# A change to a kernel

A Trainium2 kernel in raw Bass. Each change is traced through the code before it is run; then its result is given, and at the end why.

## The inputs

From the reference program:

~~~python
kernel_name = 'mk_xattn_ffn_d1_seqx_r2_228e2e'
~~~

The reference program's inputs, by name, type and shape:

~~~text
x: float32 [8, 1024, 1024]
ctx_2048: float32 [8, 64, 1024]
mask_BxS2_bk0: bool [8, 64]
L0_ffn_weight: float32 [1024, 1024]
L0_ffn_lora_A: float32 [8, 16, 1024]
L0_ffn_lora_B: float32 [8, 1024, 16]
L0_ffn_router_w: float32 [8, 1024]
~~~

## The kernel

This version passes the check below.

~~~python
import concourse.bass as bass
from concourse import mybir
from contextlib import ExitStack
def xattn_lora_moe_kernel(
    nc: bass.Bass,
    x_in: bass.AP,
    xT_in: bass.AP,
    ctx_in: bass.AP,
    mask_in: bass.AP,
    wT_in: bass.AP,
    bT_in: bass.AP,
    out: bass.AP,
):
    f32 = mybir.dt.float32
    f32r = mybir.dt.float32r
    u8 = mybir.dt.uint8
    u32 = mybir.dt.uint32
    ALU = mybir.AluOpType
    ACT = mybir.ActivationFunctionType
    AX = mybir.AxisListType
    P = 128
    NT, _, D = x_in.shape
    NB, M, _ = ctx_in.shape
    ER, O = bT_in.shape
    WC = wT_in.shape[2]
    LR = WC - O
    E = LR - ER
    R = ER // E
    C = D // P
    HC = C // 2
    H = 512
    TPB = NT // NB
    T2 = 2 * P
    XS = 4
    EPS = 1e-5
    SCALING = 2.0
    SCALE = float(D) ** -0.5
    MASKED = 1e30
    assert D == 2 * H and O == 2 * H and M * 2 == P and ER == P and TPB % XS == 0
    SIDE = WC // 6 * 2
    W0 = O - 2 * SIDE
    GROUPS = [(0, W0 + LR), (W0 + LR, SIDE), (W0 + LR + SIDE, SIDE)]
    OUTS = [(0, W0), (W0, SIDE), (W0 + SIDE, SIDE)]
    G = len(GROUPS)
    def count(tile, per, more=0):
        b, j = tile
        return b * (TPB * per) + (j * per + more)
    def after(tile, n):
        return (tile[0], tile[1] + n)
    def exists(tile):
        return not isinstance(tile[0], int) or tile[0] * TPB + tile[1] < NT
    def slot(tile):
        return tile[1] % XS
    def pairs(tile, per, more=0):
        b, j = tile
        return b * (TPB // 2 * per) + (j // 2 * per + more)
    stack = ExitStack()
    with stack:
        def sb(name, shape, dt=f32):
            return stack.enter_context(nc.sbuf_tensor(name, shape, dt))
        def ps(name, shape):
            return stack.enter_context(nc.psum_tensor(name, shape, f32))
        def sem(name):
            return stack.enter_context(nc.semaphore(name))
        w_hi = sb("w_hi", [P, C, WC], f32r)
        w_lo = sb("w_lo", [P, C, WC], f32r)
        b_hi = sb("b_hi", [P, O], f32r)
        b_lo = sb("b_lo", [P, O], f32r)
        w_raw = [sb(f"w_raw{i}", [P, C, GROUPS[0][1]]) for i in range(2)]
        b_raw = sb("b_raw", [P, O])
        ctxT = sb("ctxT", [P, C, 2 * M], f32r)
        ctx_hi = sb("ctx_hi", [P, D], f32r)
        ctx_lo = sb("ctx_lo", [P, D], f32r)
        ctx_raw = sb("ctx_raw", [P, D])
        ctx_centred = sb("ctx_centred", [P, D])
        ctx_stats = sb("ctx_stats", [P, 12])
        ctx_mean_var = sb("ctx_mean_var", [P, 2])
        mask_raw = sb("mask_raw", [P, M], u8)
        mask_f = sb("mask_f", [P, M])
        mask_bias = sb("mask_bias", [P, M])
        any_valid = sb("any_valid", [P, 1])
        x = sb("x", [P, XS, D])
        xn2 = sb("xn2", [P, D])
        xT_raw = sb("xT_raw", [P, 2, C, T2])
        xT_hi = sb("xT_hi", [P, C, T2], f32r)
        xT_lo = sb("xT_lo", [P, C, T2], f32r)
        sT = sb("sT", [P, T2])
        xT2_hi = sb("xT2_hi", [P, 2, C, P], f32r)
        xT2_lo = sb("xT2_lo", [P, 2, C, P], f32r)
        ident = sb("ident", [P, P])
        iota8 = sb("iota8", [P, E])
        neg_half = sb("neg_half", [P, 1])
        stats1 = sb("stats1", [P, 12])
        mean_var1 = sb("mean_var1", [P, 2])
        var_eps1 = sb("var_eps1", [P, 1])
        rstd1 = sb("rstd1", [P, 1])
        stats2 = sb("stats2", [P, 12])
        mean_var2 = sb("mean_var2", [P, 2])
        var_eps2 = sb("var_eps2", [P, 1])
        rstd2 = sb("rstd2", [P, 1])
        s_part = sb("s_part", [P, M])
        s_all = sb("s_all", [P, M])
        neg_max = sb("neg_max", [P, 1])
        e_all = sb("e_all", [P, M])
        e_split = sb("e_split", [P, 2 * M], f32r)
        e_sum = sb("e_sum", [P, 1])
        e_inv = sb("e_inv", [P, 1])
        e_scale = sb("e_scale", [P, 1])
        eT = sb("eT", [P, P], f32r)
        top8 = sb("top8", [P, 8])
        top8_at = sb("top8_at", [P, 8], u32)
        top2_at = sb("top2_at", [P, 2])
        gate_num = sb("gate_num", [P, 2])
        gate_den = sb("gate_den", [P, 1])
        gate_inv = sb("gate_inv", [P, 1])
        gate = sb("gate", [P, 2])
        gate_a = sb("gate_a", [P, E])
        gate_b = sb("gate_b", [P, E])
        w_dense = sb("w_dense", [P, E])
        h = sb("h", [P, ER])
        hT_hi = sb("hT_hi", [P, P], f32r)
        hT_lo = sb("hT_lo", [P, P], f32r)
        base_ps = [ps(f"base_ps{g}", [P, H]) for g in range(G)]
        s_ps = ps("s_ps", [P, H])
        ro_ps = ps("ro_ps", [P, D])
        tp_ps = ps("tp_ps", [P, D])
        st_ps = ro_ps[:, 0:2 * M]
        et_ps = ro_ps[:, H:H + P]
        lr_ps = base_ps[0][:, W0:W0 + LR]
        def half(t, i):
            return t[:, i * H:(i + 1) * H]
        def chunks(t, i):
            return t[:, i * HC:(i + 1) * HC, :].rearrange("p c n -> p (c n)")
        def both_rows(t, i):
            return half(t, i).rearrange("p (c k m) -> p c k m", c=HC, k=2)[:, :, 0, :]
        def w_columns(t, g):
            c0, n = GROUPS[g]
            return t[:, :, c0:c0 + n]
        x_loaded = [sem(f"x_loaded{s}") for s in range(XS)]
        stored = [sem(f"stored{s}") for s in range(XS)]
        xT_loaded = [sem(f"xT_loaded{i}") for i in range(2)]
        ctx_loaded = [sem(f"ctx_loaded{i}") for i in range(3)]
        w_loaded = [sem(f"w_loaded{g}") for g in range(G)]
        b_loaded = sem("b_loaded")
        constants_ready = sem("constants_ready")
        ident_zeroed = sem("ident_zeroed")
        waits_alone = sem("waits_alone")
        w_hi_done = sem("w_hi_done")
        w_split = sem("w_split")
        b_hi_done = sem("b_hi_done")
        b_split = sem("b_split")
        ctx_step = sem("ctx_step")
        ctxT_done = sem("ctxT_done")
        ctxT_hi_done = sem("ctxT_hi_done")
        ctxT_split = sem("ctxT_split")
        ctx_hi_done = sem("ctx_hi_done")
        ctx_split = sem("ctx_split")
        mask_step = sem("mask_step")
        ln1_step = sem("ln1_step")
        rstd1_done = sem("rstd1_done")
        xT_hi_done = sem("xT_hi_done")
        xT_split = sem("xT_split")
        sT_done = sem("sT_done")
        sT_copied = sem("sT_copied")
        scores_done = sem("scores_done")
        softmax_step = sem("softmax_step")
        exp_done = sem("exp_done")
        e_split_done = sem("e_split_done")
        eT_done = sem("eT_done")
        eT_copied = sem("eT_copied")
        readout_done = sem("readout_done")
        x1_done = sem("x1_done")
        ln2_step = sem("ln2_step")
        rstd2_done = sem("rstd2_done")
        xn2_done = sem("xn2_done")
        x2T_done = sem("x2T_done")
        x2T_hi_done = sem("x2T_hi_done")
        x2T_split = sem("x2T_split")
        lr_done = sem("lr_done")
        router_step = sem("router_step")
        gate_exp_done = sem("gate_exp_done")
        h_done = sem("h_done")
        hT_done = sem("hT_done")
        hT_hi_done = sem("hT_hi_done")
        hT_split = sem("hT_split")
        base_done = sem("base_done")
        FREE = G
        out_done = sem("out_done")
        block = stack.enter_context(nc.Block())
        @block.sync
        def _(sp):
            def load_x(tile):
                b, j = tile
                sp.dma_start(x[:, slot(tile), :], x_in[b * TPB + j]).then_inc(x_loaded[slot(tile)], 16)
            def load_xT(tile):
                b, j = tile
                k = j // 2 % 2
                sp.dma_start(xT_raw[:, k], xT_in[b * (TPB // 2) + j // 2]).then_inc(xT_loaded[k], 16)
            def load_ctx(b):
                sp.dma_start(ctx_raw[0:M, :], ctx_in[b]).then_inc(ctx_loaded[0], 16)
                sp.dma_start(ctx_raw[M:P, :], ctx_in[b]).then_inc(ctx_loaded[1], 16)
                sp.dma_start(mask_raw[:, :], mask_in[b].partition_broadcast(P)).then_inc(ctx_loaded[2], 16)
            def load_w(g):
                c0, n = GROUPS[g]
                sp.dma_start(w_raw[g % 2][:, :, 0:n], wT_in[:, :, c0:c0 + n]).then_inc(w_loaded[g], 16)
            load_ctx(0)
            load_xT((0, 0))
            load_x((0, 0))
            load_w(0)
            load_w(1)
            load_x((0, 1))
            sp.dma_start(b_raw[:, :], bT_in).then_inc(b_loaded, 16)
            sp.wait_ge(w_split, 1)
            load_w(2)
            load_xT((0, 2))
            for j in range(2, XS):
                load_x((0, j))
            def step(tile):
                b, j = tile
                sp.wait_ge(out_done, count(tile, G, FREE + G))
                sp.dma_start(out[b * TPB + j], x[:, slot(tile), :]).then_inc(stored[slot(tile)], 16)
                if j % 2 == 0 and exists(after(tile, 4)):
                    sp.wait_ge(xT_split, pairs(tile, 1, 2))
                    load_xT(after(tile, 4))
                if exists(after(tile, XS)):
                    sp.wait_ge(stored[slot(tile)], b * (16 * TPB // XS) + 16 * (j // XS + 1))
                    load_x(after(tile, XS))
                if j == 0 and exists((b, TPB)):
                    sp.wait_ge(ctx_split, b + 1)
                    sp.wait_ge(mask_step, b * 3 + 3)
                    load_ctx(b + 1)
            with sp.Fori(0, NB - 1) as b:
                for j in range(TPB):
                    step((b, j))
            for j in range(TPB):
                step((NB - 1, j))
            for s in range(XS):
                sp.wait_ge(stored[s], 16 * NT // XS)
        @block.gpsimd
        def _(pool):
            pool.memset(ident[:, :], 0.0).then_inc(ident_zeroed, 1)
            pool.wait_ge(ident_zeroed, 1)
            pool.affine_select(out=ident[:, :], in_=ident[:, :], compare_op=ALU.not_equal, fill=1.0,
                               base=0, pattern=[[-1, P]], channel_multiplier=1).then_inc(constants_ready, 1)
            for e in range(E):
                pool.memset(iota8[:, e:e + 1], float(e)).then_inc(constants_ready, 1)
            pool.memset(gate_num[:, 0:1], 1.0).then_inc(constants_ready, 1)
            pool.memset(neg_half[:, :], -0.5).then_inc(constants_ready, 1)
            pool.wait_ge(constants_ready, E + 3)
            def rstd(tile, var_eps, out_, steps, done):
                pool.wait_ge(steps, count(tile, 4, 4))
                pool.tensor_tensor(out_[:, :], var_eps[:, :], neg_half[:, :], ALU.pow).then_inc(done, 1)
            def norm1(tile):
                rstd(tile, var_eps1, rstd1, ln1_step, rstd1_done)
            def norm2(tile):
                rstd(tile, var_eps2, rstd2, ln2_step, rstd2_done)
            def step(tile):
                if exists(after(tile, 2)):
                    norm1(after(tile, 2))
                if exists(after(tile, 1)):
                    norm2(after(tile, 1))
            norm1((0, 0))
            norm1((0, 1))
            norm2((0, 0))
            with pool.Fori(0, NB - 1) as b:
                for j in range(TPB):
                    step((b, j))
            for j in range(TPB):
                step((NB - 1, j))
        @block.scalar
        def _(act):
            def ctxT_high(b):
                for i in range(2):
                    act.wait_ge(ctxT_done, b * 2 + i + 1)
                    act.copy(ctxT[:, i * HC:(i + 1) * HC, 0:M], both_rows(tp_ps, i)).then_inc(ctxT_hi_done, 1)
            def ctx_high(b):
                act.wait_ge(ctx_loaded[0], b * 16 + 16)
                act.wait_ge(ctx_loaded[1], b * 16 + 16)
                act.wait_ge(readout_done, count((b, 0), 2))
                act.copy(ctx_hi[:, :], ctx_raw[:, :]).then_inc(ctx_hi_done, 1)
            def xT_high(tile):
                b, j = tile
                k = j // 2 % 2
                act.wait_ge(xT_loaded[k], b * (16 * TPB // 4) + 16 * (j // 4 + 1))
                act.wait_ge(sT_done, pairs(tile, 1))
                act.copy(xT_hi[:, :, :], xT_raw[:, k]).then_inc(xT_hi_done, 1)
            def sT_copy(tile):
                act.wait_ge(sT_done, pairs(tile, 1, 1))
                act.wait_ge(scores_done, count(tile, 1))
                act.copy(sT[:, :], s_ps[:, 0:T2]).then_inc(sT_copied, 1)
            def softmax_exp(tile):
                act.wait_ge(softmax_step, count(tile, 5, 3))
                act.wait_ge(e_split_done, count(tile, 1))
                act.wait_ge(x1_done, count(tile, 2))
                act.wait_ge(eT_done, count(tile, 1))
                act.activation(e_all[:, :], s_all[:, :], ACT.Exp, bias=neg_max[:, :],
                               accum_out=e_sum[:, :]).then_inc(exp_done, 1)
                act.activation(e_split[:, 0:M], s_all[:, :], ACT.Exp, bias=neg_max[:, :]).then_inc(exp_done, 1)
            def eT_copy(tile):
                act.wait_ge(eT_done, count(tile, 1, 1))
                act.wait_ge(readout_done, count(tile, 2))
                act.copy(eT[:, :], et_ps).then_inc(eT_copied, 1)
            def x2T_high(tile):
                for i in range(2):
                    act.wait_ge(x2T_done, count(tile, 2, i + 1))
                    act.copy(chunks(xT2_hi[:, tile[1] % 2], i), half(tp_ps, i)).then_inc(x2T_hi_done, 1)
            def gate_exp(tile):
                act.wait_ge(router_step, count(tile, 9, 1))
                act.activation(gate_num[:, 1:2], top8[:, 0:1], ACT.Exp, bias=top8[:, 1:2],
                               scale=-1.0).then_inc(gate_exp_done, 1)
            def hT_high(tile):
                act.wait_ge(hT_done, count(tile, 1, 1))
                act.copy(hT_hi[:, :], s_ps[:, 0:P]).then_inc(hT_hi_done, 1)
            def w_high(g):
                n = GROUPS[g][1]
                act.wait_ge(w_loaded[g], 16)
                act.copy(w_columns(w_hi, g), w_raw[g % 2][:, :, 0:n]).then_inc(w_hi_done, 1)
            def step(tile):
                b, j = tile
                nxt, nxt2 = after(tile, 1), after(tile, 2)
                if exists(nxt):
                    softmax_exp(nxt)
                if j % 2 == 0 and exists(nxt2):
                    xT_high(nxt2)
                if exists(nxt):
                    eT_copy(nxt)
                gate_exp(tile)
                if j == TPB - 3 and exists((b, TPB)):
                    ctxT_high(b + 1)
                hT_high(tile)
                if exists(nxt):
                    x2T_high(nxt)
                if j % 2 == 0 and exists(nxt2):
                    sT_copy(nxt2)
                if j == TPB - 2 and exists((b, TPB)):
                    ctx_high(b + 1)
            act.wait_ge(constants_ready, E + 3)
            ctx_high(0)
            xT_high((0, 0))
            ctxT_high(0)
            sT_copy((0, 0))
            w_high(0)
            softmax_exp((0, 0))
            eT_copy((0, 0))
            w_high(1)
            x2T_high((0, 0))
            act.wait_ge(b_loaded, 16)
            act.copy(b_hi[:, :], b_raw[:, :]).then_inc(b_hi_done, 1)
            w_high(2)
            with act.Fori(0, NB - 1) as b:
                for j in range(TPB):
                    step((b, j))
            for j in range(TPB):
                step((NB - 1, j))
        @block.vector
        def _(dve):
            def mask(b):
                dve.wait_ge(ctx_loaded[2], b * 16 + 16)
                dve.tensor_copy(mask_f[:, :], mask_raw[:, :]).then_inc(mask_step, 1)
                dve.wait_ge(mask_step, b * 3 + 1)
                dve.tensor_scalar(mask_bias[:, :], mask_f[:, :], -1.0, MASKED, ALU.add, ALU.mult)\
                   .then_inc(mask_step, 1)
                dve.reduce_max(any_valid[:, :], mask_f[:, :], AX.X).then_inc(mask_step, 1)
            def ctx_centre(b):
                dve.wait_ge(ctx_loaded[0], b * 16 + 16)
                dve.wait_ge(ctx_loaded[1], b * 16 + 16)
                for i in range(2):
                    dve.bn_stats(ctx_stats[:, 6 * i:6 * i + 6], half(ctx_raw, i)).then_inc(ctx_step, 1)
                dve.wait_ge(ctx_step, b * 4 + 2)
                dve.sem_inc(waits_alone, 1)
                dve.bn_aggr(ctx_mean_var[:, :], ctx_stats[:, :]).then_inc(ctx_step, 1)
                dve.wait_ge(ctx_step, b * 4 + 3)
                dve.tensor_scalar(ctx_centred[:, :], ctx_raw[:, :], ctx_mean_var[:, 0:1], None, ALU.subtract)\
                   .then_inc(ctx_step, 1)
            def ctxT_low(b):
                for i in range(2):
                    c = slice(i * HC, (i + 1) * HC)
                    dve.wait_ge(ctxT_hi_done, b * 2 + i + 1)
                    dve.tensor_tensor(ctxT[:, c, M:2 * M], both_rows(tp_ps, i), ctxT[:, c, 0:M].bitcast(f32),
                                      ALU.subtract).then_inc(ctxT_split, 1)
            def ctx_low(b):
                dve.wait_ge(ctx_hi_done, b + 1)
                dve.tensor_tensor(ctx_lo[:, :], ctx_raw[:, :], ctx_hi[:, :].bitcast(f32),
                                  ALU.subtract).then_inc(ctx_split, 1)
            def norm_stats(tile, stats, mean_var, var_eps, steps, times):
                for i in range(2):
                    dve.bn_stats(stats[:, 6 * i:6 * i + 6], half(x[:, slot(tile), :], i)).then_inc(steps, 1)
                dve.wait_ge(steps, count(tile, 4, 2))
                dve.sem_inc(waits_alone, 1)
                dve.bn_aggr(mean_var[:, :], stats[:, :]).then_inc(steps, 1)
                dve.wait_ge(steps, count(tile, 4, 3))
                dve.tensor_scalar(var_eps[:, :], mean_var[:, 1:2], EPS, times, ALU.add, ALU.mult).then_inc(steps, 1)
            def norm1_stats(tile):
                b, j = tile
                dve.wait_ge(x_loaded[slot(tile)], b * (16 * TPB // XS) + 16 * (j // XS + 1))
                norm_stats(tile, stats1, mean_var1, var_eps1, ln1_step, SCALE ** -2)
            def xT_low(tile):
                dve.wait_ge(xT_hi_done, pairs(tile, 1, 1))
                dve.tensor_tensor(xT_lo[:, :, :], xT_raw[:, tile[1] // 2 % 2], xT_hi[:, :, :].bitcast(f32),
                                  ALU.subtract).then_inc(xT_split, 1)
            def softmax_scores(tile):
                b, j = tile
                if j % TPB == 0:
                    dve.wait_ge(mask_step, b * 3 + (j // TPB * 3 + 3))
                dve.wait_ge(rstd1_done, count(tile, 1, 1))
                dve.wait_ge(scores_done, count(tile, 1, 1))
                dve.scalar_tensor_tensor(out=s_part[:, :], in0=st_ps[:, M:2 * M], scalar=rstd1[:, :],
                                         in1=mask_bias[:, :], op0=ALU.mult, op1=ALU.add).then_inc(softmax_step, 1)
                dve.wait_ge(softmax_step, count(tile, 5, 1))
                dve.scalar_tensor_tensor(out=s_all[:, :], in0=st_ps[:, 0:M], scalar=rstd1[:, :],
                                         in1=s_part[:, :], op0=ALU.mult, op1=ALU.add).then_inc(softmax_step, 1)
                dve.wait_ge(softmax_step, count(tile, 5, 2))
                dve.tensor_reduce(out=neg_max[:, :], in_=s_all[:, :], axis=AX.X, op=ALU.max,
                                  negate=True).then_inc(softmax_step, 1)
            def softmax_split(tile):
                dve.wait_ge(exp_done, count(tile, 2, 2))
                dve.tensor_tensor(e_split[:, M:2 * M], e_all[:, :], e_split[:, 0:M].bitcast(f32),
                                  ALU.subtract).then_inc(e_split_done, 1)
                dve.reciprocal(e_inv[:, :], e_sum[:, :]).then_inc(softmax_step, 1)
                dve.wait_ge(softmax_step, count(tile, 5, 4))
                dve.tensor_tensor(e_scale[:, :], e_inv[:, :], any_valid[:, :], ALU.mult).then_inc(softmax_step, 1)
            def add_readout(tile):
                dve.wait_ge(softmax_step, count(tile, 5, 5))
                for i in range(2):
                    xh = half(x[:, slot(tile), :], i)
                    dve.wait_ge(readout_done, count(tile, 2, i + 1))
                    dve.scalar_tensor_tensor(out=xh, in0=half(ro_ps, i), scalar=e_scale[:, :], in1=xh,
                                             op0=ALU.mult, op1=ALU.add).then_inc(x1_done, 1)
            def norm2_stats(tile):
                dve.wait_ge(x1_done, count(tile, 2, 2))
                norm_stats(tile, stats2, mean_var2, var_eps2, ln2_step, 1.0)
            def norm2(tile):
                dve.wait_ge(rstd2_done, count(tile, 1, 1))
                dve.wait_ge(x2T_done, count(tile, 2))
                dve.tensor_scalar(xn2[:, :], x[:, slot(tile), :], mean_var2[:, 0:1], rstd2[:, :],
                                  ALU.subtract, ALU.mult).then_inc(xn2_done, 1)
            def x2T_low(tile):
                k = tile[1] % 2
                for i in range(2):
                    dve.wait_ge(x2T_hi_done, count(tile, 2, i + 1))
                    dve.tensor_tensor(chunks(xT2_lo[:, k], i), half(tp_ps, i), chunks(xT2_hi[:, k], i).bitcast(f32),
                                      ALU.subtract).then_inc(x2T_split, 1)
            def router_top(tile):
                logits = lr_ps[:, ER:LR]
                dve.wait_ge(lr_done, count(tile, 1, 1))
                dve.sem_inc(waits_alone, 1)
                dve.max(top8[:, :], logits).then_inc(router_step, 1)
                dve.wait_ge(router_step, count(tile, 9, 1))
                dve.sem_inc(waits_alone, 1)
                dve.max_index(top8_at[:, :], top8[:, :], logits).then_inc(router_step, 1)
                dve.wait_ge(router_step, count(tile, 9, 2))
                dve.tensor_copy(top2_at[:, :], top8_at[:, 0:2]).then_inc(router_step, 1)
            def router_gate(tile):
                dve.wait_ge(gate_exp_done, count(tile, 1, 1))
                dve.tensor_scalar_add(gate_den[:, :], gate_num[:, 1:2], 1.0).then_inc(router_step, 1)
                dve.wait_ge(router_step, count(tile, 9, 4))
                dve.reciprocal(gate_inv[:, :], gate_den[:, :]).then_inc(router_step, 1)
                dve.wait_ge(router_step, count(tile, 9, 5))
                dve.tensor_scalar(gate[:, :], gate_num[:, :], gate_inv[:, :], SCALING, ALU.mult, ALU.mult)\
                   .then_inc(router_step, 1)
                dve.wait_ge(router_step, count(tile, 9, 6))
                dve.tensor_scalar(gate_a[:, :], iota8[:, :], top2_at[:, 0:1], gate[:, 0:1], ALU.is_equal, ALU.mult)\
                   .then_inc(router_step, 1)
                dve.tensor_scalar(gate_b[:, :], iota8[:, :], top2_at[:, 1:2], gate[:, 1:2], ALU.is_equal, ALU.mult)\
                   .then_inc(router_step, 1)
                dve.wait_ge(router_step, count(tile, 9, 8))
                dve.tensor_tensor(w_dense[:, :], gate_a[:, :], gate_b[:, :], ALU.add).then_inc(router_step, 1)
                dve.wait_ge(router_step, count(tile, 9, 9))
                dve.tensor_tensor(h[:, :].rearrange("p (e r) -> p e r", r=R),
                                  lr_ps[:, 0:ER].rearrange("p (e r) -> p e r", r=R),
                                  w_dense[:, :].unsqueeze(2).to_broadcast([P, E, R]),
                                  ALU.mult).then_inc(h_done, 1)
            def hT_low(tile):
                dve.wait_ge(hT_hi_done, count(tile, 1, 1))
                dve.tensor_tensor(hT_lo[:, :], s_ps[:, 0:P], hT_hi[:, :].bitcast(f32),
                                  ALU.subtract).then_inc(hT_split, 1)
            def add_base(tile, g):
                o0, n = OUTS[g]
                xg = x[:, slot(tile), o0:o0 + n]
                dve.wait_ge(base_done, count(tile, G, g + 1))
                dve.tensor_tensor(xg, base_ps[g][:, 0:n], xg, ALU.add).then_inc(out_done, 1)
            def w_low(g):
                dve.wait_ge(w_hi_done, g + 1)
                dve.tensor_tensor(w_columns(w_lo, g), w_raw[g % 2][:, :, 0:GROUPS[g][1]],
                                  w_columns(w_hi, g).bitcast(f32), ALU.subtract).then_inc(w_split, 1)
            def step(tile):
                b, j = tile
                nxt, nxt2 = after(tile, 1), after(tile, 2)
                if exists(nxt):
                    softmax_scores(nxt)
                    softmax_split(nxt)
                if exists(nxt2):
                    norm1_stats(nxt2)
                if j % 2 == 0 and exists(nxt2):
                    xT_low(nxt2)
                router_top(tile)
                router_gate(tile)
                if j == TPB - 3 and exists((b, TPB)):
                    ctxT_low(b + 1)
                if exists(nxt):
                    add_readout(nxt)
                    norm2_stats(nxt)
                hT_low(tile)
                if exists(nxt):
                    norm2(nxt)
                if j == TPB - 4 and exists((b, TPB)):
                    ctx_centre(b + 1)
                if exists(nxt):
                    x2T_low(nxt)
                if j == TPB - 2 and exists((b, TPB)):
                    ctx_low(b + 1)
                    mask(b + 1)
                for g in range(G):
                    add_base(tile, g)
            dve.sem_inc(out_done, FREE)
            dve.wait_ge(constants_ready, E + 3)
            ctx_centre(0)
            mask(0)
            ctx_low(0)
            xT_low((0, 0))
            ctxT_low(0)
            norm1_stats((0, 0))
            softmax_scores((0, 0))
            softmax_split((0, 0))
            w_low(0)
            norm1_stats((0, 1))
            add_readout((0, 0))
            norm2_stats((0, 0))
            norm2((0, 0))
            w_low(1)
            x2T_low((0, 0))
            dve.wait_ge(b_hi_done, 1)
            dve.tensor_tensor(b_lo[:, :], b_raw[:, :], b_hi[:, :].bitcast(f32), ALU.subtract).then_inc(b_split, 1)
            w_low(2)
            with dve.Fori(0, NB - 1) as b:
                for j in range(TPB):
                    step((b, j))
            for j in range(TPB):
                step((NB - 1, j))
        @block.tensor
        def _(pe):
            def three(out_, a_hi, a_lo, w_h, w_l, start, stop, again=False):
                pe.matmul(out_, a_hi, w_h, start=start, stop=False, skip_group_check=again)
                pe.matmul(out_, a_hi, w_l, start=False, stop=False, skip_group_check=again)
                return pe.matmul(out_, a_lo, w_h, start=False, stop=stop, skip_group_check=again)
            def transposes(ps_, src, done):
                for c in range(C):
                    mm = pe.transpose(ps_[:, c * P:(c + 1) * P], src[:, c * P:(c + 1) * P], ident[:, :])
                    if c % HC == HC - 1:
                        mm.then_inc(done, 1)
            def ctx_transposes(b):
                pe.wait_ge(ctx_step, b * 4 + 4)
                transposes(tp_ps, ctx_centred, ctxT_done)
            def pair_scores(tile):
                b, j = tile
                if j % TPB == 0:
                    pe.wait_ge(ctxT_split, b * 2 + (j // TPB * 2 + 2))
                pe.wait_ge(xT_split, pairs(tile, 1, 1))
                for c in range(C):
                    pe.matmul(s_ps[:, 0:T2], ctxT[:, c, :], xT_hi[:, c, :], start=(c == 0), stop=False)
                    mm = pe.matmul(s_ps[:, 0:T2], ctxT[:, c, :], xT_lo[:, c, :], start=False, stop=(c == C - 1))
                mm.then_inc(sT_done, 1)
            def scores(tile):
                k = tile[1] % 2
                pe.wait_ge(sT_copied, pairs(tile, 1, 1))
                pe.wait_ge(x1_done, count(tile, 2))
                pe.transpose(st_ps, sT[:, k * P:(k + 1) * P], ident[:, :]).then_inc(scores_done, 1)
            def e_transpose(tile):
                pe.wait_ge(e_split_done, count(tile, 1, 1))
                pe.transpose(et_ps, e_split[:, :].bitcast(f32), ident[:, :]).then_inc(eT_done, 1)
            def readout(tile):
                b, j = tile
                if j % TPB == 0:
                    pe.wait_ge(ctx_split, b + j // TPB + 1)
                pe.wait_ge(eT_copied, count(tile, 1, 1))
                for i in range(2):
                    pe.matmul(half(ro_ps, i), eT[:, :], half(ctx_hi, i), start=True, stop=False)
                    pe.matmul(half(ro_ps, i), eT[:, :], half(ctx_lo, i), start=False, stop=True)\
                      .then_inc(readout_done, 1)
            def x2_transposes(tile):
                pe.wait_ge(xn2_done, count(tile, 1, 1))
                pe.wait_ge(x2T_split, count(tile, 2))
                transposes(tp_ps, xn2, x2T_done)
            def base(tile, g, chunks_):
                k = tile[1] % 2
                ps_ = base_ps[g][:, 0:GROUPS[g][1]]
                if chunks_[0] == 0:
                    if tile[1] == 0:
                        pe.wait_ge(w_split, g + 1)
                    pe.wait_ge(out_done, count(tile, G, g + 1))
                for c in chunks_:
                    mm = three(ps_, xT2_hi[:, k, c, :], xT2_lo[:, k, c, :], w_columns(w_hi, g)[:, c, :],
                               w_columns(w_lo, g)[:, c, :], c == 0, g == 0 and c == C - 1)
                if g == 0 and c == C - 1:
                    mm.then_inc(lr_done, 1)
            def h_transpose(tile):
                pe.wait_ge(h_done, count(tile, 1, 1))
                pe.transpose(s_ps[:, 0:P], h[:, :], ident[:, :]).then_inc(hT_done, 1)
            def lora_second(tile, g):
                o0, n = OUTS[g]
                if tile[1] == 0:
                    pe.wait_ge(b_split, 1)
                pe.wait_ge(hT_split, count(tile, 1, 1))
                three(base_ps[g][:, 0:n], hT_hi[:, :], hT_lo[:, :], b_hi[:, o0:o0 + n], b_lo[:, o0:o0 + n],
                      False, True, again=(g == 0)).then_inc(base_done, 1)
            def step(tile):
                b, j = tile
                nxt, nxt2 = after(tile, 1), after(tile, 2)
                if exists(nxt):
                    scores(nxt)
                pe.wait_ge(x2T_split, count(tile, 2, 2))
                base(tile, 0, range(C))
                if exists(nxt):
                    e_transpose(nxt)
                base(tile, 1, range(3))
                if j == TPB - 3 and exists((b, TPB)):
                    ctx_transposes(b + 1)
                if exists(nxt):
                    readout(nxt)
                base(tile, 1, range(3, C))
                base(tile, 2, range(4))
                h_transpose(tile)
                if exists(nxt):
                    if j == TPB - 3 and exists((b, TPB)):
                        pe.wait_ge(ctxT_split, b * 2 + 4)
                    x2_transposes(nxt)
                lora_second(tile, 0)
                lora_second(tile, 1)
                if j % 2 == 0 and exists(nxt2):
                    pair_scores(nxt2)
                base(tile, 2, range(4, C))
                lora_second(tile, 2)
            pe.wait_ge(constants_ready, E + 3)
            ctx_transposes(0)
            pair_scores((0, 0))
            scores((0, 0))
            e_transpose((0, 0))
            readout((0, 0))
            pe.wait_ge(ctxT_split, 2)
            x2_transposes((0, 0))
            with pe.Fori(0, NB - 1) as b:
                for j in range(TPB):
                    step((b, j))
            for j in range(TPB):
                step((NB - 1, j))
def kernel(x, ctx_2048, mask_BxS2_bk0, L0_ffn_weight, L0_ffn_lora_A, L0_ffn_lora_B, L0_ffn_router_w):
    import numpy as np
    import concourse.bacc as bacc
    from concourse import mybir as mb
    from concourse.bass_utils import run_bass_kernel_spmd
    P = 128
    def by_contraction(a):
        n, d = a.shape
        return np.ascontiguousarray(a.T.reshape(d // P, P, n).transpose(1, 0, 2))
    x, ctx, mask = np.asarray(x), np.asarray(ctx_2048), np.asarray(mask_BxS2_bk0)
    weight, lora_a, lora_b, router = (
        np.asarray(a) for a in (L0_ffn_weight, L0_ffn_lora_A, L0_ffn_lora_B, L0_ffn_router_w))
    B, S, D = x.shape
    E, R, _ = lora_a.shape
    O = weight.shape[0]
    w0 = O - 2 * ((O + E * R + E) // 6 * 2)
    arrays = {
        "x": np.ascontiguousarray(x.reshape(B * S // P, P, D)),
        "xT": np.stack([by_contraction(rows) for rows in x.reshape(B * S // (2 * P), 2 * P, D)]),
        "ctx": np.ascontiguousarray(ctx),
        "mask": np.ascontiguousarray(mask),
        "wT": by_contraction(np.concatenate([weight[:w0], lora_a.reshape(E * R, D), router, weight[w0:]])),
        "bT": np.ascontiguousarray(lora_b.transpose(0, 2, 1).reshape(E * R, O)),
    }
    nc = bacc.Bacc("TRN2", target_bir_lowering=False, num_devices=1)
    args = [nc.dram_tensor(f"in_{n}", a.shape, mb.dt.from_np(a.dtype), kind="ExternalInput").ap()
            for n, a in arrays.items()]
    out = nc.dram_tensor("out", (B * S // P, P, O), mb.dt.float32, kind="ExternalOutput").ap()
    xattn_lora_moe_kernel(nc, *args, out)
    r = run_bass_kernel_spmd(nc, [{f"in_{n}": a for n, a in arrays.items()}], core_ids=[0])
    return r.results[0]["out"].reshape(B, S, O)
~~~

## The check

Each version is built for the chip and then run in the instruction-level simulator with its race detector on. The run must end, and the outputs must be finite and agree with the reference within bounds. A version can fail by a data race, a semaphore race, a deadlock, NaN or inf, wrong values, a read of memory that it has not written, or a refusal by the build. The simulator fills memory that was never written with NaN and refuses most reads of bytes that still belong to an earlier tile.

## Change 1, to the kernel above

~~~diff
--- before.py
+++ after.py
@@ -133,6 +133,8 @@
             return t[:, i * HC:(i + 1) * HC, :].rearrange("p c n -> p (c n)")
         def both_rows(t, i):
             return half(t, i).rearrange("p (c k m) -> p c k m", c=HC, k=2)[:, :, 0, :]
+        def c_half(t, i):
+            return t[:, i * HC:(i + 1) * HC, :]
         def w_columns(t, g):
             c0, n = GROUPS[g]
             return t[:, :, c0:c0 + n]
@@ -220,7 +222,7 @@
                 sp.wait_ge(out_done, count(tile, G, FREE + G))
                 sp.dma_start(out[b * TPB + j], x[:, slot(tile), :]).then_inc(stored[slot(tile)], 16)
                 if j % 2 == 0 and exists(after(tile, 4)):
-                    sp.wait_ge(xT_split, pairs(tile, 1, 2))
+                    sp.wait_ge(xT_split, pairs(tile, 2, 4))
                     load_xT(after(tile, 4))
                 if exists(after(tile, XS)):
                     sp.wait_ge(stored[slot(tile)], b * (16 * TPB // XS) + 16 * (j // XS + 1))
@@ -278,12 +280,12 @@
                 act.wait_ge(ctx_loaded[1], b * 16 + 16)
                 act.wait_ge(readout_done, count((b, 0), 2))
                 act.copy(ctx_hi[:, :], ctx_raw[:, :]).then_inc(ctx_hi_done, 1)
-            def xT_high(tile):
+            def xT_high(tile, i):
                 b, j = tile
                 k = j // 2 % 2
                 act.wait_ge(xT_loaded[k], b * (16 * TPB // 4) + 16 * (j // 4 + 1))
                 act.wait_ge(sT_done, pairs(tile, 1))
-                act.copy(xT_hi[:, :, :], xT_raw[:, k]).then_inc(xT_hi_done, 1)
+                act.copy(c_half(xT_hi, i), c_half(xT_raw[:, k], i)).then_inc(xT_hi_done, 1)
             def sT_copy(tile):
                 act.wait_ge(sT_done, pairs(tile, 1, 1))
                 act.wait_ge(scores_done, count(tile, 1))
@@ -320,8 +322,8 @@
                 nxt, nxt2 = after(tile, 1), after(tile, 2)
                 if exists(nxt):
                     softmax_exp(nxt)
-                if j % 2 == 0 and exists(nxt2):
-                    xT_high(nxt2)
+                if exists(after(tile, 2 + j % 2)):
+                    xT_high(after(tile, 2 + j % 2), 1 - j % 2)
                 if exists(nxt):
                     eT_copy(nxt)
                 gate_exp(tile)
@@ -336,9 +338,11 @@
                     ctx_high(b + 1)
             act.wait_ge(constants_ready, E + 3)
             ctx_high(0)
-            xT_high((0, 0))
+            xT_high((0, 0), 0)
+            xT_high((0, 0), 1)
             ctxT_high(0)
             sT_copy((0, 0))
+            xT_high((0, 2), 0)
             w_high(0)
             softmax_exp((0, 0))
             eT_copy((0, 0))
@@ -394,10 +398,10 @@
                 b, j = tile
                 dve.wait_ge(x_loaded[slot(tile)], b * (16 * TPB // XS) + 16 * (j // XS + 1))
                 norm_stats(tile, stats1, mean_var1, var_eps1, ln1_step, SCALE ** -2)
-            def xT_low(tile):
-                dve.wait_ge(xT_hi_done, pairs(tile, 1, 1))
-                dve.tensor_tensor(xT_lo[:, :, :], xT_raw[:, tile[1] // 2 % 2], xT_hi[:, :, :].bitcast(f32),
-                                  ALU.subtract).then_inc(xT_split, 1)
+            def xT_low(tile, i):
+                dve.wait_ge(xT_hi_done, pairs(tile, 2, i + 1))
+                dve.tensor_tensor(c_half(xT_lo, i), c_half(xT_raw[:, tile[1] // 2 % 2], i),
+                                  c_half(xT_hi, i).bitcast(f32), ALU.subtract).then_inc(xT_split, 1)
             def softmax_scores(tile):
                 b, j = tile
                 if j % TPB == 0:
@@ -488,11 +492,12 @@
                 nxt, nxt2 = after(tile, 1), after(tile, 2)
                 if exists(nxt):
                     softmax_scores(nxt)
-                    softmax_split(nxt)
                 if exists(nxt2):
                     norm1_stats(nxt2)
-                if j % 2 == 0 and exists(nxt2):
-                    xT_low(nxt2)
+                if exists(nxt):
+                    softmax_split(nxt)
+                if exists(after(tile, 2 + j % 2)):
+                    xT_low(after(tile, 2 + j % 2), 1 - j % 2)
                 router_top(tile)
                 router_gate(tile)
                 if j == TPB - 3 and exists((b, TPB)):
@@ -517,11 +522,13 @@
             ctx_centre(0)
             mask(0)
             ctx_low(0)
-            xT_low((0, 0))
+            xT_low((0, 0), 0)
+            xT_low((0, 0), 1)
             ctxT_low(0)
             norm1_stats((0, 0))
             softmax_scores((0, 0))
             softmax_split((0, 0))
+            xT_low((0, 2), 0)
             w_low(0)
             norm1_stats((0, 1))
             add_readout((0, 0))
@@ -555,7 +562,7 @@
                 b, j = tile
                 if j % TPB == 0:
                     pe.wait_ge(ctxT_split, b * 2 + (j // TPB * 2 + 2))
-                pe.wait_ge(xT_split, pairs(tile, 1, 1))
+                pe.wait_ge(xT_split, pairs(tile, 2, 2))
                 for c in range(C):
                     pe.matmul(s_ps[:, 0:T2], ctxT[:, c, :], xT_hi[:, c, :], start=(c == 0), stop=False)
                     mm = pe.matmul(s_ps[:, 0:T2], ctxT[:, c, :], xT_lo[:, c, :], start=False, stop=(c == C - 1))
@@ -618,7 +625,7 @@
                 if exists(nxt):
                     readout(nxt)
                 base(tile, 1, range(3, C))
-                base(tile, 2, range(4))
+                base(tile, 2, range(5))
                 h_transpose(tile)
                 if exists(nxt):
                     if j == TPB - 3 and exists((b, TPB)):
@@ -628,7 +635,7 @@
                 lora_second(tile, 1)
                 if j % 2 == 0 and exists(nxt2):
                     pair_scores(nxt2)
-                base(tile, 2, range(4, C))
+                base(tile, 2, range(5, C))
                 lora_second(tile, 2)
             pe.wait_ge(constants_ready, E + 3)
             ctx_transposes(0)
~~~

### Trace

**Step 1. The diff, hunk by hunk.**
- New helper `c_half(t, i)`: slices chunks `i*HC:(i+1)*HC` of a `[P, C, n]` operand.
- SP `step`: the wait before `load_xT(after(tile, 4))` becomes `xT_split >= pairs(tile, 2, 4)`.
- ACT `xT_high(tile, i)`: copies one half of `xT_raw[:, k]` to `xT_hi`, with one `xT_hi_done` increment per half.
- ACT `step`: every step calls `xT_high(after(tile, 2 + j % 2), 1 - j % 2)`.
- ACT prologue: halves 0 and 1 of (0,0), then `xT_high((0, 2), 0)` between `sT_copy((0, 0))` and `w_high(0)`.
- DVE `xT_low(tile, i)`: one half of `xT_lo`, one `xT_split` increment per half.
- DVE `step`: `norm1_stats(nxt2)` moves ahead of `softmax_split(nxt)`; `xT_low` runs every step.
- DVE prologue: two halves of (0,0), then `xT_low((0, 2), 0)` before `w_low(0)`.
- PE `pair_scores`: waits `xT_split >= pairs(tile, 2, 2)`.
- PE `step`: group 2 of `base` is cut at 5 instead of 4.

**Step 2. Operands of the helper.** `D = 2*H = 1024`, so `C = 8` and `HC = 4`. `xT_raw[:, k]` is `[P, 8, 256]`; each half is `[P, 4, 256]`. `xT_hi` and `xT_lo` have the same chunk shape. All are SBUF operands of ACT and DVE with dim 0 as the partition, and `bitcast(f32)` keeps 4-byte elements. The shapes agree and no new memory is used.

**Step 3. Counts.** `xT_hi_done` and `xT_split` now receive 2 per pair. Order on both engines: (0,0)h0, (0,0)h1, (0,2)h0, then step 0 gives (0,2)h1, step 1 gives (0,4)h0, step 2 gives (0,4)h1. Thus `pairs(tile, 2, i + 1)` for (0,2)h0 is 2+1 = 3, for (0,2)h1 is 4, and for (0,4)h0 is 5. `pair_scores((0,2))` waits for 2+2 = 4. In a later batch, the count grows by `TPB//2*2` per trip, equal to the number of halves per trip. In the last batch, j = TPB-3 asks about j+3 = TPB, which does not exist; j = TPB-4 gives pair TPB-2, half 1. The numbers are consistent.

**Step 4. SP reload of `xT_raw`.** Step 0 loads (0,4) into slot 0. That slot's readers were both halves of (0,0), whose subtractions are `xT_split` 1 and 2. The wait is for 4, which covers them; ACT's copies precede those through `xT_hi_done`. This is closed by `sp.wait_ge(xT_split, pairs(tile, 2, 4))`.

**Step 5. ACT overwriting `xT_hi` early.** Could half 0 of (0,2) overwrite what PE still reads for (0,0)? `act.wait_ge(sT_done, pairs(tile, 1))` asks for 1, which the last matmul of `pair_scores((0,0))` gives. DVE's `xT_lo` write follows through `xT_hi_done`. No race there.

**Step 6. ACT prologue, with its load.** The call `xT_high((0, 2), 0)` has `k = 2 // 2 % 2 = 1` and waits for `xT_loaded[1] >= 0 + 16*(2//4 + 1) = 16`. Who raises `xT_loaded[1]`? Only `load_xT` of pairs with k = 1; the first is `load_xT((0, 2))` in the SP prologue. The SP order is:
`load_ctx(0)`, `load_xT((0, 0))`, `load_x((0, 0))`, `load_w(0)`, `load_w(1)`, `load_x((0, 1))`, `b_raw`, `sp.wait_ge(w_split, 1)`, `load_w(2)`, `load_xT((0, 2))`.
No hunk touches this list. `load_xT((0,0))` raises `xT_loaded[0]`, another semaphore. The DMA therefore stands behind `w_split >= 1`.

**Step 7. Who raises `w_split` first?** `w_low(0)` on DVE does, after `dve.wait_ge(w_hi_done, g + 1)`, that is `w_hi_done >= 1`. The only first increment of `w_hi_done` is `w_high(0)` on ACT. In the new prologue, `w_high(0)` is written after `xT_high((0, 2), 0)`. ACT's queue is in order, and its own wait holds everything behind it.

The cycle is:
- ACT waits on `xT_loaded[1] >= 16`, which needs SP's `load_xT((0, 2))`.
- SP waits on `w_split >= 1`, which needs DVE's `w_low(0)`.
- DVE's `w_low(0)` needs `w_hi_done >= 1`, which needs ACT's `w_high(0)`, behind ACT's present wait.

Is there another way out? `dve.sem_inc` touches only `out_done` and `waits_alone`. Nothing else increments `w_split`, `w_hi_done` or `xT_loaded[1]`. The value of `xT_loaded[1]` stays 0.

**Step 8. DVE's actual stopping place.** DVE passes both halves of (0,0), `ctxT_low(0)`, `norm1_stats((0, 0))` and `softmax_scores((0, 0))`. `softmax_split((0, 0))` then waits for `exp_done >= 2`, and `softmax_exp((0, 0))` also sits behind ACT's blocked call. DVE therefore stops even before its own `xT_low((0, 2), 0)`, which would itself need `xT_hi_done >= 3`. PE stops in `e_transpose((0, 0))` at `e_split_done >= 1`. Every compute engine depends on the blocked ACT queue, except for Pool's `norm1((0, 0))`, which finishes before it stops at `norm1((0, 1))`.

**Step 9. Can anything fail before the stop?** Up to there ACT runs `ctx_high(0)`, two halves of (0,0), `ctxT_high(0)` and `sT_copy((0, 0))`. Each half has a loaded source. PE begins `pair_scores((0,0))` only at `xT_split >= 2`, so both halves of `xT_hi` and `xT_lo` are written. No unordered access appears.

**Step 10. Remaining places.** Moving `norm1_stats(nxt2)` ahead of `softmax_split(nxt)`: `var_eps1` was already read for nxt, since `softmax_scores(nxt)` waited for `rstd1_done`. `rstd1` is overwritten only after the new `ln1_step` count, issued behind a reduction whose wait for `softmax_step` 2 covers both reads of `rstd1`. The cut at 5 keeps chunks 0–4 and 5–7 in one accumulation group: `c == 0` starts it, and bank `base_ps[2]` receives no other matmul between.

**Step 11. Weighing.** The only fault found is the cycle in the prologue, met on every schedule before any output is stored: ACT on `xT_loaded[1]`, SP on `w_split`, DVE waiting on ACT. The forecast is a deadlock.

Verdict before the run: it deadlocks (chance of passing: 2 in 100).

### Result

The version deadlocked.

~~~text
DeadlockException: Deadlock detected!
simulate(): machine quiescent with 16 timeline(s) still parked — deadlock:
  core 0 I-2488: parked on SemWait { wait: SyncWait { sync_type: semaphore, id: 140, ant_name: Some("e_split_done"), wait_mode: sem_ge_imm, wait_value: Some(1), wait_reg: None }, receive_overhead_ns: 29 }
  core 0 I-305: parked on SemWait { wait: SyncWait { sync_type: semaphore, id: 131, ant_name: Some("ln1_step"), wait_mode: sem_ge_imm, wait_value: Some(8), wait_reg: None }, receive_overhead_ns: 35 }
  core 0 I-414: parked on SemWait { wait: SyncWait { sync_type: semaphore, id: 109, ant_name: Some("xT_loaded1"), wait_mode: sem_ge_imm, wait_value: Some(16), wait_reg: None }, receive_overhead_ns: 4 }
  core 0 I-62: parked on SemWait { wait: SyncWait { sync_type: semaphore, id: 121, ant_name: Some("w_split"), wait_mode: sem_ge_imm, wait_value: Some(1), wait_reg: None }, receive_overhead_ns: 0 }
  core 0 I-940: parked on SemWait { wait: SyncWait { sync_type: semaphore, id: 139, ant_name: Some("exp_done"), wait_mode: sem_ge_imm, wait_value: Some(2), wait_reg: None }, receive_overhead_ns: 7 }
[cut]
~~~

## Trying a fix

Steps 6 to 8 found this cycle: I-414 is ACT at xT_loaded1 >= 16, I-62 is SP at w_split >= 1, and I-940 is DVE at exp_done >= 2. The first load into xT_raw slot 1 needs no free w_raw, so it can be issued before SP's wait.

~~~diff
--- before.py
+++ after.py
@@ -213,7 +213,7 @@
             load_x((0, 1))
             sp.dma_start(b_raw[:, :], bT_in).then_inc(b_loaded, 16)
+            load_xT((0, 2))
             sp.wait_ge(w_split, 1)
             load_w(2)
-            load_xT((0, 2))
             for j in range(2, XS):
                 load_x((0, j))
~~~

The first fill of `xT_raw` slot 1 overwrites nothing, so it needs no wait. ACT then reaches `w_high(0)`, and DVE's `w_low(0)` releases SP for `load_w(2)`. Counts and space stay the same. The remaining risk is a race hidden behind the deadlock in the later halves. Slot reloads wait for `xT_split` 4, 6 and so on, past both halves of the pair being replaced, and `xT_hi` is rewritten only after `sT_done`, so a pass is expected. Chance of passing: 94 in 100.

The patched version passed the check.

The pass confirms that issuing `load_xT((0, 2))` ahead of SP's wait opens the ring, and that the later halves race nowhere in the simulator; the patched version was not run on a chip. The patch cures the fault, adds no wait and keeps the prologue calls `xT_high((0, 2), 0)` and `xT_low((0, 2), 0)` in place. It gives up only that `load_w(2)` was issued before this load. Moving ACT's call just behind `w_high(0)` would not do: `softmax_exp((0, 0))` would still be behind it, and DVE's `w_low(0)` behind `softmax_split((0, 0))`.

## Why change 1 failed

The deciding rule is from the code: an engine's program does not go past its own unmet wait. Before the change, ACT's first use of `xT_raw` slot 1 came in step 0, behind all three `w_high` calls, so SP could pass its wait first. A chip would hang too: the Trainium skill's page on debugging hangs lists unsatisfiable semaphore waits as a usual cause.

The trace in hindsight. The forecast was right, by the true cause. Steps 6 and 7 decided it, and step 8 named the places where DVE, PE and Pool stopped.

Step 1 is too wide: "every step calls `xT_high(after(tile, 2 + j % 2), 1 - j % 2)`". The `exists` guard skips the call at j = TPB-3, TPB-2 and TPB-1 of the last batch, as step 3 partly records. The same holds for its "`xT_low` runs every step", since the DVE call stands behind the same guard. The counts of step 3, the reordered `norm1_stats` and the cut at 5 of step 10 stay in the patched version, which passed.

To carry over. When a call that waits for a later tile's load is moved earlier in an engine's program, find where the loading engine issues that tile's DMA, and check that no wait ahead of the DMA needs, directly or through other engines, work queued behind the moved call. If the DMA fills a fresh buffer, issue it ahead of that wait; if the call is placed elsewhere instead, test the call on the other engine that waits for its result in the same way.
